# A change to a kernel

A Trainium2 kernel in raw Bass. Each change is traced through the code before it is run; then its result is given, and at the end why.

## The inputs

From the reference program:

~~~python
kernel_name = 'mk_gps_d1_gnn_r8_1d2c93'
~~~

The reference program's inputs, by name, type and shape:

~~~text
x: float32 [1250, 1024]
src: int32 [21250]
dst: int32 [21250]
edge_type_8: int32 [21250]
L0_gnn_weight: float32 [8, 1024, 1024]
L0_gnn_root: float32 [1024, 1024]
L0_gnn_bias: float32 [1024]
L0_gnn_w_gate: float32 [2048, 1024]
L0_gnn_b_gate: float32 [1024]
L0_mix_Wq: float32 [1024, 1024]
L0_mix_bq: float32 [1024]
L0_mix_Wk: float32 [1024, 1024]
L0_mix_bk: float32 [1024]
L0_mix_Wv: float32 [1024, 1024]
L0_mix_bv: float32 [1024]
L0_mix_Wo: float32 [1024, 1024]
L0_mix_bo: float32 [1024]
L0_mix_rf: float32 [256, 64]
L0_ffn_W_f: float32 [1024, 2048]
L0_ffn_b_f: float32 [1024]
L0_ffn_W_i: float32 [1024, 2048]
L0_ffn_b_i: float32 [1024]
L0_ffn_W_o: float32 [1024, 2048]
L0_ffn_b_o: float32 [1024]
L0_ffn_W_c: float32 [1024, 2048]
L0_ffn_b_c: float32 [1024]
~~~

## The kernel

This version passes the check below. Parts that the changes do not touch are left out, as marked.

~~~python
from contextlib import ExitStack
import numpy as np
import concourse.bass as bass
from concourse import mybir
F32 = mybir.dt.float32
F32R = mybir.dt.float32r
F16 = mybir.dt.float16
I32 = mybir.dt.int32
U32 = mybir.dt.uint32
ALU = mybir.AluOpType
ACT = mybir.ActivationFunctionType
AX = mybir.AxisListType
P = 128
N = 1250
D = 1024
R = 8
TT = 125
NT = N // TT
KB = D // P
HC = 512
NPAD = 1280
EP, EJ = 125, 180
NB = R * NT
CAP = 3
NC = NB * CAP
NH, HD, M = 16, 64, 256
EPS = 1e-5
SIZE = {F32: 4, F32R: 4, I32: 4, U32: 4, F16: 2}
MID = "Internal"
XS = 1024.0
NEG = -1e30
STEP_QK, STEP_TM, STEP_REL, STEP_GATE, STEP_WO, STEP_LSTM = 0, 4, 10, 26, 28, 30
def mm3(nc, out, a, b, first, last):
    nc.tensor.matmul(out, a[0], b[0], start=first, stop=False)
    nc.tensor.matmul(out, a[0], b[1], start=False, stop=False)
    return nc.tensor.matmul(out, a[1], b[0], start=False, stop=last)
class Chain:
    def __init__(self, eng, sem, base=0):
        self.eng, self.sem, self.base, self.n = eng, sem, base, 0
    def add(self, ins):
        ins.then_inc(self.sem, 1)
        self.n += 1
        return ins
    def wait(self):
        self.eng.wait_ge(self.sem, self.base + self.n)
    def link(self, ins):
        self.add(ins)
        self.wait()
class Memory:
    def __init__(self, nc):
        self.nc = nc
        self.base = (nc.sbuf_base + 63) // 64 * 64
        self.end = nc.sbuf_usable_end
        self.cursor = 0
    def at(self, name, shape, dt, offset):
        size = int(np.prod(shape[1:])) * SIZE[dt]
        assert self.base + offset + size <= self.end, (name, offset, size, self.end - self.base)
        return self.nc.alloc_sbuf_tensor_at(name, shape, dt, offset=self.base + offset)
    def next(self, name, shape, dt):
        t = self.at(name, shape, dt, self.cursor)
        self.cursor += (int(np.prod(shape[1:])) * SIZE[dt] + 31) // 32 * 32
        return t
def phase_project(nc, mem, io, keep):
# ... lines 64 to 67 left out
    x_all = mem.at("p_x_all", [TT, NT, D], F32, 3 * half)
    hl = [mem.at(f"p_hl{s}", [TT, 2 * D], F16, 3 * half + NT * D * 4 + s * D * 4) for s in range(2)]
# ... lines 70 to 76 left out
    CB = 5
    NCH = NB // CB
# ... lines 79 to 106 left out
    with ExitStack() as ctx:
        def sem(name):
            return ctx.enter_context(nc.semaphore("p_" + name))
        ring = ctx.enter_context(nc.psum_tensor("p_ring", [P, 4, HC], F32))
        ps_t = ctx.enter_context(nc.psum_tensor("p_ps_t", [P, 4, HC], F32))
# ... lines 112 to 119 left out
        xn_ready, h16_ready, l16_ready = sem("xn_ready"), sem("h16_ready"), sem("l16_ready")
        tr_done, xT_hi_ready, xT_lo_ready = sem("tr_done"), sem("xT_hi_ready"), sem("xT_lo_ready")
        xn_stored = sem("xn_stored")
        hl_stored = [sem(f"hl_stored{s}") for s in range(2)]
        gemm_done, qk_evac, tm_evac = sem("gemm_done"), sem("qk_evac"), sem("tm_evac")
        stored = [sem(f"stored{s}") for s in range(4)]
        pad_zero, pad_stored = sem("pad_zero"), sem("pad_stored")
        dve_step = sem("dve_step")
        tot_ready, base_ready, base_read = sem("tot_ready"), sem("base_ready"), sem("base_read")
        job_ready, job_used, table_done = sem("job_ready"), sem("job_used"), sem("table_done")
        block = ctx.enter_context(nc.Block())
        x_rows = io["x"].rearrange("(t p) d -> p t d", p=TT)
        xn_rows = io["xn"].rearrange("(t p) d -> p t d", p=TT)
        QK_CH = [(0, 4 * TT), (4 * TT, 4 * TT), (8 * TT, 2 * TT)]
        def turned(t):
            return ps_t[:, 2 * (t % 2):2 * (t % 2) + 2, 0:4 * TT].rearrange("p b (k t) -> p b k t", t=TT)
        @block.sync
        def _(sp):
            for i in range(NT // 2):
                sp.dma_start(x_all[:, 2 * i:2 * i + 2, :], x_rows[:, 2 * i:2 * i + 2, :]).then_inc(x_landed[i], 16)
                if i == 1:
                    sp.dma_start(raw[0][:, :, :], io["w"][0]).then_inc(w_landed[0], 16)
            for i in range(NT // 2):
                sp.wait_ge(xn_ready, 2 * i + 2)
                sp.dma_start(xn_rows[:, 2 * i:2 * i + 2, :], x_all[:, 2 * i:2 * i + 2, :]).then_inc(xn_stored, 16)
            sp.wait_ge(xn_stored, 16 * NT // 2)
            sp.wait_ge(xT_lo_ready, 4)
            sp.wait_ge(l16_ready, 4)
            for s in range(1, STEP_REL):
                if s >= 2:
                    sp.wait_ge(w_lo, 4 * (s - 1))
                sp.dma_start(raw[s % 2][:, :, :], io["w"][s]).then_inc(w_landed[s % 2], 16)
                if s >= STEP_TM:
                    m = s - STEP_TM
                    if m == 0:
                        sp.wait_ge(pad_stored, 48)
                    if m >= 2:
                        sp.wait_ge(tm_evac, 4 + NT * (m - 1))
                    sp.dma_start(bias_bc[m % 2][:, :], io["bias_tm"][m:m + 1, :].to_broadcast([TT, HC])
                                 ).then_inc(bias_landed[m % 2], 16)
        def split_hi(slot, sem_val):
            nc.scalar.wait_ge(w_landed[slot], sem_val)
            for c in range(4):
                nc.scalar.activation(whi[slot][:, 2 * c:2 * c + 2, :], raw[slot][:, 2 * c:2 * c + 2, :],
                                     ACT.Copy).then_inc(w_hi, 1)
        def split_lo_part(s, slot, c):
            nc.vector.wait_ge(w_hi, 4 * s + (c + 1))
            nc.vector.tensor_tensor(wlo[slot][:, 2 * c:2 * c + 2, :], raw[slot][:, 2 * c:2 * c + 2, :],
                                    whi[slot][:, 2 * c:2 * c + 2, :].bitcast(F32), ALU.subtract
                                    ).then_inc(w_lo, 1)
        def split_lo(s, slot):
            for c in range(4):
                split_lo_part(s, slot, c)
        @block.gpsimd
        def _(pool):
# ... lines 175 to 186 left out
                               pattern=[[-1, P]], channel_multiplier=1).then_inc(consts, 1)
            pool.affine_select(out=below[:, :], in_=below[:, :], compare_op=ALU.is_ge, fill=0.0, base=-1,
                               pattern=[[1, EP]], channel_multiplier=-1).then_inc(consts, 1)
            pool.wait_ge(pad_zero, 1)
            pad = NPAD - N
            pool.dma_start(io["qkT"].rearrange("(b p) t -> p b t", p=P)[:, :, N:NPAD],
                           pads[:, 0:2 * KB * pad].rearrange("p (b t) -> p b t", t=pad)).then_inc(pad_stored, 16)
            for c in range(2):
                pool.dma_start(io["tm"][N:NPAD, c * HC:(c + 1) * HC], pads[0:pad, :]).then_inc(pad_stored, 16)
            for t in range(NT):
                pool.wait_ge(l16_ready, t + 1)
                pool.dma_start(io["rows"][t * TT:(t + 1) * TT, :], hl[t % 2][:, :]).then_inc(hl_stored[t % 2], 16)
            with pool.Fori(0, 2) as m:
                for u in range(24):
                    h, c, dd = u // 12, u % 12 // 4, u % 4
                    c0, cn = QK_CH[c]
                    pool.wait_ge(qk_evac, 24 * m + (u + 5))
                    pool.dma_start(io["qkT"][bass.ds(m * D + (4 * h + dd) * P, P), c0:c0 + cn],
                                   stage[u % 4][:, 0:cn]).then_inc(stored[u % 4], 16)
            with pool.Fori(0, 3) as m:
                for u in range(2 * NT):
# ... lines 208 to 214 left out
        def _(act):
            act.dma_start(edges[:, :, :], io["edges"]).then_inc(edges_landed, 16)
            act.sem_inc(qk_evac, 4)
            def root(p):
                act.wait_ge(var_ready, p + 1)
                act.activation(std[:, 2 * p:2 * p + 2], mv[:, 2 * p:2 * p + 2, 1], ACT.Sqrt, bias=eps[:, :]
                               ).then_inc(std_ready, 1)
            def evacuate(m, u):
                c, dd = u % 12 // 4, u % 4
                cn = QK_CH[c][1]
                act.wait_ge(gemm_done, 24 * m + (u + 1))
                if 24 * m + u >= 4:
                    act.wait_ge(stored[u % 4], 16 * (6 * m + u // 4))
                act.activation(stage[u % 4][:, 0:cn], ring[:, u % 4, 0:cn], ACT.Identity,
                               bias=bias_qk[:, m, 4 * (u // 12) + dd:4 * (u // 12) + dd + 1]).then_inc(qk_evac, 1)
            root(0)
            for t in range(NT):
                if t % 2 == 0 and t + 2 < NT:
                    root(t // 2 + 1)
                act.wait_ge(xn_ready, t + 1)
                if t >= 2:
                    act.wait_ge(hl_stored[t % 2], 16 * (t // 2))
                act.activation(hl[t % 2][:, 0:D], x_all[:, t, :], ACT.Copy, scale=XS).then_inc(h16_ready, 1)
                act.wait_ge(tr_done, t + 1)
                act.activation(xT_hi[:, :, t * TT:(t + 1) * TT].rearrange("p (b k) t -> p b k t", b=2), turned(t),
                               ACT.Copy).then_inc(xT_hi_ready, 1)
                if t == 1:
                    split_hi(0, 16)
                if t == 4:
                    act.wait_ge(bqk_landed, 16)
                if t >= 5:
                    evacuate(0, t - 5)
            act.wait_ge(l16_ready, 8)
            act.wait_ge(xn_stored, 16 * NT // 2)
            split_hi(1, 16)
            for m in range(2):
                for h in range(2):
                    for v in range(12):
                        u = 12 * h + v
                        if 24 * m + u >= 5:
                            evacuate(m, u)
                    split_hi(h, 16 * m + 32)
            for s in range(STEP_TM + 2, STEP_REL):
                act.wait_ge(gemm_done, 48 + NT * (s - STEP_TM - 1))
                split_hi(s % 2, 16 * (s // 2 + 1))
        @block.vector
        def _(dve):
            dve.sem_inc(tm_evac, 4)
            ch = Chain(dve, dve_step)
            ch.add(dve.memset(eps[:, :], EPS))
            def statistics(p):
                dve.wait_ge(x_landed[p], 16)
                for t in (2 * p, 2 * p + 1):
                    for h in range(2):
                        ch.add(dve.bn_stats(stats[:, t, h, :], x_all[:, t, h * HC:(h + 1) * HC]))
                ch.wait()
                for t in (2 * p, 2 * p + 1):
                    last = dve.bn_aggr(mv[:, t, :], stats[:, t, :, :].rearrange("p a b -> p (a b)"))
                last.then_inc(var_ready, 1)
                dve.wait_ge(std_ready, p + 1)
                sl = slice(2 * p, 2 * p + 2)
                inverse_root(dve, ch, rstd[:, sl], std[:, sl], mv[:, sl, 1], EPS)
            def normalise(t):
                dve.tensor_scalar(x_all[:, t, :], x_all[:, t, :], mv[:, t, 0:1], rstd[:, t:t + 1],
                                  ALU.subtract, ALU.mult).then_inc(xn_ready, 1)
            statistics(0)
            normalise(0)
            for t in range(NT):
                if t % 2 == 0 and t + 2 < NT:
                    statistics(t // 2 + 1)
                if t + 1 < NT:
                    normalise(t + 1)
                dve.wait_ge(h16_ready, t + 1)
                dve.wait_ge(xn_ready, t + 1)
                dve.scalar_tensor_tensor(hl[t % 2][:, D:2 * D], x_all[:, t, :], XS, hl[t % 2][:, 0:D],
                                         ALU.mult, ALU.subtract).then_inc(l16_ready, 1)
                dve.wait_ge(xT_hi_ready, t + 1)
                sl = slice(t * TT, (t + 1) * TT)
                dve.tensor_tensor(xT_lo[:, :, sl].rearrange("p (b k) t -> p b k t", b=2), turned(t),
                                  xT_hi[:, :, sl].bitcast(F32).rearrange("p (b k) t -> p b k t", b=2),
                                  ALU.subtract).then_inc(xT_lo_ready, 1)
                if t == 1:
                    split_lo(0, 0)
            for s in range(2):
                dve.wait_ge(hl_stored[s], 16 * (NT // 2))
            split_lo(1, 1)
            dve.wait_ge(edges_landed, 16)
            dve.wait_ge(pconst, 2)
            srcf, dl, dl1, bkt, lo, hi, rank = (k[n] for n in ("srcf", "dl", "dl1", "bkt", "lo", "hi", "rank"))
            ch.link(dve.tensor_scalar(srcf[:, :], edges[:, 0, :], 0.0, float(N - 1), ALU.max, ALU.min))
            ch.add(dve.tensor_copy(dl[:, :], edges[:, 1, :]))
            ch.add(dve.tensor_copy(bkt[:, :], edges[:, 2, :]))
            ch.link(dve.memset(tmp[:, :], 0.0))
# ... lines 308 to 311 left out
            ch.add(dve.tensor_scalar(dl1[:, :], dl[:, :], 1.0, None, ALU.add))
            dve.wait_ge(xn_ready, NT)
            ch.add(dve.memset(reset[:, :, :], 1.0))
            ch.add(dve.memset(rank[:, :], 0.0))
            ch.wait()
            ch.link(dve.memset(reset[:, :, 0:1], 0.0))
            def one_hot_chunk(c):
                return dve.tensor_tensor(oh_c[:, :, :], bkt[:, :].unsqueeze(1).to_broadcast([EP, CB, EJ]),
                                         k["iota16"][0:EP, bass.ds(c * CB, CB)].unsqueeze(2).to_broadcast([EP, CB, EJ]),
                                         ALU.is_equal)
# ... lines 322 to 384 left out
        def _(pe):
            pe.wait_ge(consts, 2)
            def turn(t):
                pe.wait_ge(xn_ready, t + 1)
                if t >= 2:
                    pe.wait_ge(xT_lo_ready, t - 1)
                for kb in range(KB):
                    o = nc.tensor.transpose(ps_t[:, 2 * (t % 2) + kb // 4, (kb % 4) * TT:(kb % 4 + 1) * TT],
                                            x_all[:, t, kb * P:(kb + 1) * P], k["ident"][0:TT, 0:TT])
                o.then_inc(tr_done, 1)
# ... lines 395 to 422 left out
            def table(out, a, b, start=False, stop=False):
                return nc.tensor.matmul(out, a, b, start=start, stop=stop)
# ... lines 425 to 452 left out
def phase_attend(nc, mem, io, k):
    CH, G, NCK = P, 16, NPAD // P
    TG = CH // G
# ... lines 456 to 473 left out
    with ExitStack() as ctx:
        def sem(name):
            return ctx.enter_context(nc.semaphore("a_" + name))
        ps_f = ctx.enter_context(nc.psum_tensor("a_ps_f", [P, 2, HC], F32))
        ps_s = ctx.enter_context(nc.psum_tensor("a_ps_s", [P, 2, HC], F32))
        ps_t = ctx.enter_context(nc.psum_tensor("a_ps_t", [P, 2, HC], F32))
        ps_o = ctx.enter_context(nc.psum_tensor("a_ps_o", [P, 2, HC], F32))
# ... lines 481 to 496 left out
        def load_qk(sp, s, c):
            for j in range(2):
                sp.dma_start(qk[s][j][:, :, :], qk_rows[j][:, :, bass.ds(c * CH, CH)]).then_inc(landed[s][j], 16)
        def load_v(sp, s, c):
            for j in range(2):
                for t in range(TG):
                    sp.dma_start(v2[s][t::TG, :, j, :], v_rows[:, bass.ds(c * CH + t * G, G), :]).then_inc(landed[s][2 + j], 16)
# ... lines 504 to 511 left out
            def chunk(i, s, last):
                if not last:
                    sp.wait_ge(qk_lo_ready, 4 * i + (2 * s + 2))
                    load_qk(sp, s, 2 * i + (s + 2))
                    sp.wait_ge(o_done, 8 * i + (4 * s + 4 + 2))
                    load_v(sp, s, 2 * i + (s + 2))
                sp.wait_ge(o_evac, 8 * i + (4 * s + 4 + 2))
                sp.dma_start(att_rows[:, :, bass.ds((2 * i + s) * CH, CH)], att[s][:, :, :]
                             ).then_inc(att_stored[s], 16)
                sp.wait_ge(att_stored[s], 16 * i + 16)
                sp.sem_inc(att_free, 1)
# ... lines 523 to 530 left out
        def _(pool):
            def split_low(i, s):
                for j in range(2):
                    pool.wait_ge(qk_hi_ready, 4 * i + (2 * s + j + 1))
                    pool.tensor_tensor(qk_lo[s][j][:, :, :], qk[s][j][:, :, :], qk_hi[s][j][:, :, :].bitcast(F32),
                                       ALU.subtract).then_inc(qk_lo_ready, 1)
            pool.memset(mask[:, :], NEG).then_inc(mask_step, 1)
            for h in range(NH):
# ... lines 539 to 543 left out
            def chunk(i, s, last):
                for b in range(4):
                    pool.wait_ge(inv_ready, 8 * i + (4 * s + b + 1))
                    pool.tensor_tensor(prob[b][:, :, :], prob[b][:, :, :],
                                       sm[b % 2][:, :].unsqueeze(2).to_broadcast([P, 4, P]), ALU.mult
                                       ).then_inc(p_ready, 1)
                if not last:
                    split_low(i + 1, s)
# ... lines 552 to 558 left out
        UNITS = [(j, mh, kg, par) for j in range(2) for mh in range(2) for kg in range(2) for par in range(2)]
        @block.scalar
        def _(act):
# ... lines 562 to 564 left out
            act.wait_ge(rf_landed, 32)
            act.activation(rf_hi[:, :], rfT[:, :], ACT.Copy).then_inc(rf_hi_ready, 1)
            def split_high(i, s):
                for j in range(2):
                    act.wait_ge(landed[s][j], 16 * i + 16)
                    act.activation(qk_hi[s][j][:, :, :], qk[s][j][:, :, :], ACT.Copy).then_inc(qk_hi_ready, 1)
            def features(i, s, f0, f1):
                for f in range(f0, f1):
                    j, mh, kg, par = UNITS[f]
                    act.wait_ge(feat_done, 32 * i + (16 * s + f + 1))
                    out = feat[s][j][:, mh, :, :].rearrange("p (g i r) t -> p g r i t", g=2, r=2)[:, kg, par, :, :]
                    act.activation(out, ps_f[:, f % 2, :].rearrange("p (i t) -> p i t", i=4), ACT.Relu
                                   ).then_inc(feat_evac, 1)
            def chunk(i, s, last, peeled=False):
                def exponential(b):
                    act.wait_ge(msk_ready, 8 * i + (4 * s + b + 1))
                    act.wait_ge(t_done, 8 * i + (4 * s + b + 1))
                    act.activation(prob[b][:, :, :], msk[b][:, :, :], ACT.Exp, scale=HD ** -0.5
                                   ).then_inc(exp_done, 1)
                def transposed(b):
                    act.wait_ge(t_done, 8 * i + (4 * s + b + 1 + 4))
                    act.wait_ge(o_done, 8 * i + (4 * s + b + 1))
                    act.activation(probT[b % 2][:, :], ps_t[:, b % 2, :], ACT.Copy).then_inc(t_evac, 1)
                def next_features(f0, f1):
                    if not last:
                        features(i + s, 1 - s, f0, f1)
# ... lines 591 to 611 left out
        def _(dve):
            dve.sem_inc(s_read, 2)
            dve.sem_inc(o_evac, 2)
            dve.wait_ge(rf_hi_ready, 1)
            dve.tensor_tensor(rf_lo[:, :], rfT[:, :], rf_hi[:, :].bitcast(F32), ALU.subtract).then_inc(rf_lo_ready, 1)
            for j in range(2):
                dve.wait_ge(qk_hi_ready, j + 1)
                dve.tensor_tensor(qk_lo[0][j][:, :, :], qk[0][j][:, :, :], qk_hi[0][j][:, :, :].bitcast(F32),
                                  ALU.subtract).then_inc(qk_lo_ready, 1)
            dve.wait_ge(mask_step, NH + 1)
            def chunk(i, s):
                ch = Chain(dve, dve_step, base=(i * 2 + s) * 8)
                def shift(b):
                    dve.wait_ge(s_done, 8 * i + (4 * s + b + 1))
                    dve.wait_ge(exp_done, 8 * i + (4 * s + b + 1))
                    dve.tensor_tensor(msk[b][:, :, :], ps_s[:, b % 2, :].rearrange("p (g c) -> p g c", g=4),
                                      mask[:, :].unsqueeze(1).to_broadcast([P, 4, P]), ALU.add).then_inc(s_read, 1)
                    dve.wait_ge(s_read, 8 * i + (4 * s + b + 3))
                    ch.link(dve.reduce_max(mx[b % 2][:, :], msk[b][:, :, :], AX.X))
                    dve.tensor_tensor(msk[b][:, :, :], msk[b][:, :, :],
                                      mx[b % 2][:, :].unsqueeze(2).to_broadcast([P, 4, P]), ALU.subtract
                                      ).then_inc(msk_ready, 1)
                def total(b):
                    dve.wait_ge(exp_done, 8 * i + (4 * s + b + 1 + 4))
                    dve.wait_ge(p_ready, 8 * i + (4 * s + b + 1))
                    ch.link(dve.reduce_sum(sm[b % 2][:, :], prob[b][:, :, :], AX.X))
                    dve.reciprocal(sm[b % 2][:, :], sm[b % 2][:, :]).then_inc(inv_ready, 1)
# ... lines 639 to 666 left out
            def features(i, s, f0, f1):
                for f in range(f0, f1):
                    j, mh, kg, par = UNITS[f]
                    if f % 8 == 0:
                        pe.wait_ge(qk_lo_ready, 4 * i + (2 * s + f // 8 + 1))
                    pe.wait_ge(feat_evac, 32 * i + (16 * s + f + 1))
                    rows, cols, heads = slice(par * HD, (par + 1) * HD), slice(mh * P, (mh + 1) * P), slice(4 * kg, 4 * kg + 4)
                    mm3(nc, ps_f[:, f % 2, :], (rf_hi[rows, cols], rf_lo[rows, cols]),
                        tuple(part[s][j][rows, heads, :].rearrange("p a t -> p (a t)") for part in (qk_hi, qk_lo)),
                        True, True).then_inc(feat_done, 1)
            def chunk(i, s, last):
                pe.wait_ge(feat_evac, 32 * i + (16 * s + 16 + 2))
                def score(b):
                    pe.wait_ge(s_read, 8 * i + (4 * s + b + 1))
                    for n in range(4):
                        for mh in range(2):
                            qf, kf = (feat[s][j][:, mh, :, :].rearrange("p h t -> p (h t)")[:, 4 * b + n::G] for j in range(2))
                            o = nc.tensor.matmul(ps_s[:, b % 2, n * P:(n + 1) * P], qf, kf, start=(mh == 0), stop=(mh == 1))
                    o.then_inc(s_done, 1)
                def turn(b):
                    pe.wait_ge(p_ready, 8 * i + (4 * s + b + 3))
                    pe.wait_ge(t_evac, 8 * i + (4 * s + b + 1))
                    for n in range(4):
                        o = nc.tensor.transpose(ps_t[:, b % 2, n * P:(n + 1) * P], prob[b][:, n, :],
                                                k["ident"][:, :])
                    o.then_inc(t_done, 1)
                def weigh(b):
                    if b == 0:
                        for j in range(2):
                            pe.wait_ge(landed[s][2 + j], 16 * TG * i + 16 * TG)
                    pe.wait_ge(t_evac, 8 * i + (4 * s + b + 3))
                    pe.wait_ge(o_evac, 8 * i + (4 * s + b + 1))
                    for n in range(4):
                        o = nc.tensor.matmul(ps_o[:, b % 2, n * P:(n + 1) * P],
                                             v2[s][:, 4 * b + n, :, :].rearrange("p a d -> p (a d)"),
                                             probT[b % 2][:, n * P:(n + 1) * P], start=True, stop=True)
                    o.then_inc(o_done, 1)
                def next_features(f0, f1):
                    if not last:
                        features(i + s, 1 - s, f0, f1)
# ... lines 707 to 729 left out
def phase_relate(nc, mem, io, k):
# ... lines 731 to 738 left out
    rows = [mem.next("r_rows0", [P, CAP, 2 * D], F16)]
# ... lines 740 to 747 left out
    NW = NB + 2
    MAXR = -(-EP * EJ // (CAP * P))
    with ExitStack() as ctx:
        def sem(name):
            return ctx.enter_context(nc.semaphore("r_" + name))
        ring = ctx.enter_context(nc.psum_tensor("r_ring", [P, 4, HC], F32))
        ps_a = [ctx.enter_context(nc.psum_tensor(f"r_ps_a{s}", [P, 2, HC], F32)) for s in range(2)]
# ... lines 755 to 758 left out
        slots_ready, sums_done, hi_ready, lo_ready = sem("slots_ready"), sem("sums_done"), sem("hi_ready"), sem("lo_ready")
# ... lines 760 to 765 left out
        def rounds_of(eng):
            return eng.value_load(k["rounds"][0:1, 0:1], min_val=1, max_val=MAXR)
        @block.sync
        def _(sp):
            u_rows = io["tm"][NPAD:NPAD + N, :].rearrange("(t p) d -> p t d", p=TT)
            for g in range(NT // 2):
                sp.wait_ge(hi_ready, g + 1)
                sp.dma_start(u[:, 2 * g:2 * g + 2, :], u_rows[:, 2 * g:2 * g + 2, :]).then_inc(u_landed[g], 16)
            def load(r, h):
                sp.dma_start(raw[h][:, :, :].rearrange("p b n -> p (b n)"),
                             w_rows[bass.ds((STEP_REL + h) * P + r * 2 * P, P), :]).then_inc(w_landed[h], 16)
# ... lines 777 to 792 left out
            def gather(a, slot):
                pool.wait_ge(slots_ready, a + 1)
                pool.sem_inc(waited, 1)
                for c in range(CAP):
                    pool.indirect_dma_start(out=rows[slot][:, c, :], out_offset=None, in_=io["rows"],
                                            in_offset=bass.IndirectOffsetOnAxis(src[slot][:, c:c + 1], 0)
                                            ).then_inc(rows_landed[slot], 16)
# ... lines 800 to 804 left out
        def _(act):
            act.sem_inc(sums_done, 2)
            n = rounds_of(act)
            def high(a, g, slot):
                act.wait_ge(sums_done, a + 3)
                act.wait_ge(lo_ready, a + 1)
                act.wait_ge(gemm_done, g + 1)
                act.activation(sT_hi[slot][:, :].rearrange("p (b x) -> p b x", b=2), ps_a[slot][:, :, 0:4 * TT],
                               ACT.Copy, scale=1 / XS).then_inc(hi_ready, 1)
            with act.Fori(0, n) as rd:
                high(NW * rd, NB * rd, 0)
# ... lines 816 to 826 left out
        def _(dve):
# ... lines 828 to 831 left out
            def slots(a, col, slot):
                dve.wait_ge(sums_done, a + 1)
                for c in range(CAP):
                    dve.tensor_scalar(oh[slot][:, c, :], k["iota16"][:, 0:TT], k["slot_dst"][:, bass.ds(col + c, 1)],
                                      None, ALU.is_equal)
                dve.tensor_scalar(src[slot][:, :], k["slot_src"][:, bass.ds(col, CAP)], 0.0, None, ALU.add
                                  ).then_inc(slots_ready, 1)
            def low(a, slot):
                dve.wait_ge(hi_ready, a + 1)
                dve.scalar_tensor_tensor(sT_lo[slot][:, :].rearrange("p (b x) -> p b x", b=2),
                                         ps_a[slot][:, :, 0:4 * TT], 1 / XS,
                                         sT_hi[slot][:, :].bitcast(F32).rearrange("p (b x) -> p b x", b=2),
                                         ALU.mult, ALU.subtract).then_inc(lo_ready, 1)
            with dve.Fori(0, n) as rd:
                for a in range(2):
# ... lines 847 to 867 left out
                with dve.If(rd < n - 1):
                    ch = Chain(dve, dve_step, base=(4 + CAP - 2) * rd)
                    dve.wait_ge(sums_done, NW * rd + (NW + 2))
                    dve.wait_ge(lo_ready, NW * rd + (NW + 2))
                    ch.link(dve.tensor_scalar(k["rank"][:, :], k["rank"][:, :], float(-CAP * P), None, ALU.add))
                    slot_of_rank(dve, ch, k, tmp)
# ... lines 874 to 884 left out
        def _(pe):
# ... lines 886 to 889 left out
            def sums(a, landed, slot):
                pe.wait_ge(rows_landed[slot], landed)
                pe.wait_ge(slots_ready, a + 1)
                pe.wait_ge(lo_ready, a + 1)
                for kb in range(KB):
                    for c in range(CAP):
                        for part in range(2):
                            o = nc.tensor.matmul(ps_a[slot][:, kb // 4, (kb % 4) * TT:(kb % 4 + 1) * TT],
                                                 rows[slot][:, c, part * D + kb * P:part * D + (kb + 1) * P],
                                                 oh[slot][:, c, :], start=(c == 0 and part == 0),
                                                 stop=(c == CAP - 1 and part == 1))
                o.then_inc(sums_done, 1)
            LAND = 16 * CAP
            with pe.Fori(0, n) as rd:
                sums(NW * rd, LAND * (NW // 2) * rd + LAND, 0)
                with pe.Fori(0, R) as r:
                    for w in range(NT):
                        sums(NW * rd + NT * r + (w + 1),
                             LAND * (NW // 2) * rd + LAND * (NT // 2) * r + LAND * ((w + 1) // 2 + 1), (w + 1) % 2)
                        pe.wait_ge(lo_ready, NW * rd + NT * r + (w + 3))
                        pe.wait_ge(u_added, NB * rd + NT * r + (w + 1))
                        for h in range(2):
# ... lines 912 to 919 left out
                with pe.If(rd < n - 1):
                    pe.wait_ge(lo_ready, NW * rd + (NW + 2))
                    banks = [ps_a[0][:, s, 0:NC] for s in range(2)]
                    for b in banks:
# ... lines 924 to 934 left out
def phase_update(nc, mem, io, k):
# ... lines 936 to 941 left out
    aT_hi = [mem.next(f"g_aT_hi{s}", [P, KB * TT], F32R) for s in range(2)]
    aT_lo = [mem.next(f"g_aT_lo{s}", [P, KB * TT], F32R) for s in range(2)]
    attn = [mem.next(f"g_attn{s}", [P, KB, TT], F32) for s in range(2)]
# ... lines 945 to 953 left out
    with ExitStack() as ctx:
        def sem(name):
            return ctx.enter_context(nc.semaphore("g_" + name))
        ring = ctx.enter_context(nc.psum_tensor("g_ring", [P, 4, HC], F32))
        ps_t = [ctx.enter_context(nc.psum_tensor(f"g_ps_t{s}", [P, 2, HC], F32)) for s in range(2)]
# ... lines 959 to 962 left out
        turned, hi_ready, lo_ready = sem("turned"), sem("hi_ready"), sem("lo_ready")
# ... lines 964 to 967 left out
        GRP = (slice(0, NT // 2), slice(NT // 2, NT))
# ... lines 969 to 985 left out
        def _(pool):
            pool.dma_start(bo_bc[:, :], io["bo"].to_broadcast([TT, D])).then_inc(bo_landed, 16)
            def load_attn(t):
                if t >= 2:
                    pool.wait_ge(lo_ready, NT + t - 1)
                pool.dma_start(attn[t % 2][:, :, :], io["attnT"][:, t * TT:(t + 1) * TT]
                               .rearrange("(b p) t -> p b t", p=P)).then_inc(a_landed[t % 2], 16)
# ... lines 993 to 1007 left out
        def split_w_hi(act, m, h):
            act.wait_ge(w_landed[h], 16 * (m + 1))
            for c in range(4):
                act.activation(whi[h][:, 2 * c:2 * c + 2, :], raw[h][:, 2 * c:2 * c + 2, :], ACT.Copy).then_inc(w_hi, 1)
        def split_w_lo(dve, m, h):
            for c in range(4):
                dve.wait_ge(w_hi, 8 * m + 4 * h + c + 1)
                dve.tensor_tensor(wlo[h][:, 2 * c:2 * c + 2, :], raw[h][:, 2 * c:2 * c + 2, :],
                                  whi[h][:, 2 * c:2 * c + 2, :].bitcast(F32), ALU.subtract).then_inc(w_lo, 1)
        @block.scalar
        def _(act):
            def high(t):
                act.wait_ge(turned, t + 1)
                if t >= 2:
                    act.wait_ge(gemm_done, t - 1)
                act.activation(aT_hi[t % 2][:, :].rearrange("p (b x) -> p b x", b=2), ps_t[t % 2][:, :, 0:4 * TT],
                               ACT.Copy).then_inc(hi_ready, 1)
            high(0)
            split_w_hi(act, 0, 0)
# ... lines 1027 to 1034 left out
            def high_attn(t):
                act.wait_ge(a_landed[t % 2], 16 * (t // 2 + 1))
                act.wait_ge(gemm_done, NT + t - 1)
                act.activation(aT_hi[t % 2][:, :], attn[t % 2][:, :, :].rearrange("p b t -> p (b t)"), ACT.Copy
                               ).then_inc(hi_ready, 1)
            high_attn(0)
            act.wait_ge(half_done, 1)
# ... lines 1042 to 1044 left out
            split_w_hi(act, 1, 1)
            def root(g):
                act.wait_ge(var_ready, g + 1)
                act.activation(std[:, GRP[g]], mv[:, GRP[g], 1], ACT.Sqrt, bias=eps[:, :]).then_inc(std_ready, 1)
# ... lines 1049 to 1052 left out
            root(1)
        @block.vector
        def _(dve):
            ch = Chain(dve, dve_step)
            def low(t):
                dve.wait_ge(hi_ready, t + 1)
                dve.tensor_tensor(aT_lo[t % 2][:, :].rearrange("p (b x) -> p b x", b=2), ps_t[t % 2][:, :, 0:4 * TT],
                                  aT_hi[t % 2][:, :].bitcast(F32).rearrange("p (b x) -> p b x", b=2), ALU.subtract
                                  ).then_inc(lo_ready, 1)
            low(0)
            split_w_lo(dve, 0, 0)
            low(1)
            split_w_lo(dve, 0, 1)
            for t in range(NT):
                if 1 <= t < NT - 1:
                    low(t + 1)
                for j in range(3):
                    dve.wait_ge(t_landed[t % 2][j], 16 * (t // 2 + 1))
                dve.wait_ge(tanh_ready, t + 1)
                ch.add(dve.tensor_tensor(th[t % 2][:, :], th[t % 2][:, :], xn_t[t % 2][:, :], ALU.subtract))
                dve.wait_ge(gemm_done, t + 1)
                z = z0_t[t % 2][:, :].rearrange("p (b x) -> p b x", b=2)
                dve.tensor_tensor(z, ring[0:TT, 2 * (t % 2):2 * (t % 2) + 2, :], z, ALU.add).then_inc(ring_read, 1)
                dve.wait_ge(ring_read, t + 1)
                ch.link(dve.tensor_tensor(th[t % 2][:, :], th[t % 2][:, :], z0_t[t % 2][:, :], ALU.mult))
                dve.wait_ge(xx_step, 2 * t + 2)
                dve.tensor_tensor(u[:, t, :], th[t % 2][:, :], xx_t[t % 2][:, :], ALU.add).then_inc(tiles_used, 1)
            def low_attn(t):
                dve.wait_ge(hi_ready, NT + t + 1)
                dve.tensor_tensor(aT_lo[t % 2][:, :], attn[t % 2][:, :, :].rearrange("p b t -> p (b t)"),
                                  aT_hi[t % 2][:, :].bitcast(F32), ALU.subtract).then_inc(lo_ready, 1)
            def variances(g):
                ch.wait()
                for t in range(NT)[GRP[g]]:
                    o = dve.bn_aggr(mv[:, t, :], stats[:, t, :, :].rearrange("p a b -> p (a b)"))
                o.then_inc(var_ready, 1)
            def inverse_roots(g):
                dve.wait_ge(std_ready, g + 1)
                inverse_root(dve, ch, rstd[:, GRP[g]], std[:, GRP[g]], mv[:, GRP[g], 1], EPS)
            low_attn(0)
            split_w_lo(dve, 1, 0)
            low_attn(1)
            split_w_lo(dve, 1, 1)
            dve.wait_ge(tiles_used, NT)
            ch.link(dve.memset(eps[:, :], EPS))
            for t in range(NT):
                if 1 <= t < NT - 1:
                    low_attn(t + 1)
                dve.wait_ge(gemm_done, NT + t + 1)
                ut = u[:, t, :].rearrange("p (b x) -> p b x", b=2)
# ... lines 1103 to 1116 left out
        def _(pe):
            def turn(t):
                if t >= 2:
                    pe.wait_ge(lo_ready, t - 1)
                for kb in range(KB):
                    o = nc.tensor.transpose(ps_t[t % 2][:, kb // 4, (kb % 4) * TT:(kb % 4 + 1) * TT],
                                            u[:, t, kb * P:(kb + 1) * P], k["ident"][0:TT, 0:TT])
                o.then_inc(turned, 1)
            def gemm(t, m):
                pe.wait_ge(lo_ready, NT * m + t + 1)
                if NT * m + t >= 2:
                    if m == 0:
# ... lines 1129 to 1150 left out
def phase_ffn(nc, mem, io, k):
# ... lines 1152 to 1167 left out
    STEPS = 6
    with ExitStack() as ctx:
        def sem(name):
            return ctx.enter_context(nc.semaphore("f_" + name))
        ring = ctx.enter_context(nc.psum_tensor("f_ring", [P, 4, HC], F32))
        ps_t = [ctx.enter_context(nc.psum_tensor(f"f_ps_t{s}", [P, 2, HC], F32)) for s in range(2)]
# ... lines 1174 to 1177 left out
        y_ready, turned, hi_ready, lo_ready = sem("y_ready"), sem("turned"), sem("hi_ready"), sem("lo_ready")
# ... lines 1179 to 1185 left out
            def load(q):
                if q >= 1:
                    sp.wait_ge(w_lo, 4 * q)
                    sp.dma_start(raw[:, :, :], io["w"][STEP_LSTM + q]).then_inc(w_landed, 16)
                if q >= 2:
                    sp.wait_ge(pre_ready, NT * (q - 1))
                sp.dma_start(bias[q % 2][:, :], io["bias_lstm"][q:q + 1, :].to_broadcast([TT, HC])
                             ).then_inc(bias_landed[q % 2], 16)
# ... lines 1194 to 1203 left out
        def slot_of(v):
            return (NT * (3 * (v // NT) + 2) + v % NT) % 4
        def stores_before(v):
            return sum(1 for w in range(v) if slot_of(w) == slot_of(v))
        def store(pool, v):
            c, t = divmod(v, NT)
            pool.wait_ge(out_ready, v + 1)
            pool.dma_start(io["out"][t * TT:(t + 1) * TT, c * HC:(c + 1) * HC], pre[slot_of(v)][:, :]
                           ).then_inc(out_stored[slot_of(v)], 16)
# ... lines 1213 to 1228 left out
        def split_w_hi(act, q):
            act.wait_ge(w_landed, 16 * (q + 1))
            if q >= 2:
                act.wait_ge(gemm_done, NT * (q - 1))
            for c in range(4):
                act.activation(whi[q % 2][:, 2 * c:2 * c + 2, :], raw[:, 2 * c:2 * c + 2, :], ACT.Copy).then_inc(w_hi, 1)
        def split_w_lo(dve, q):
            for c in range(4):
                dve.wait_ge(w_hi, 4 * q + c + 1)
                dve.tensor_tensor(wlo[q % 2][:, 2 * c:2 * c + 2, :], raw[:, 2 * c:2 * c + 2, :],
                                  whi[q % 2][:, 2 * c:2 * c + 2, :].bitcast(F32), ALU.subtract).then_inc(w_lo, 1)
        @block.scalar
        def _(act):
            split_w_hi(act, 0)
            def high(t):
                act.wait_ge(turned, t + 1)
                act.activation(yT_hi[:, :, t * TT:(t + 1) * TT].rearrange("p (b k) t -> p b k t", b=2),
                               ps_t[t % 2][:, :, 0:4 * TT].rearrange("p b (k t) -> p b k t", t=TT), ACT.Copy
                               ).then_inc(hi_ready, 1)
            high(0)
            for q in range(STEPS):
# ... lines 1250 to 1267 left out
        def _(dve):
            ch = Chain(dve, dve_step)
            split_w_lo(dve, 0)
            def normalise(t):
                dve.wait_ge(x2_landed[t % 2], 16 * (t // 2))
                dve.tensor_scalar(y[t % 2][:, :], y[t % 2][:, :], mv[:, t, 0:1], rstd[:, t:t + 1],
                                  ALU.subtract, ALU.mult).then_inc(y_ready, 1)
            def low(t):
                dve.wait_ge(hi_ready, t + 1)
                sl = slice(t * TT, (t + 1) * TT)
                dve.tensor_tensor(yT_lo[:, :, sl].rearrange("p (b k) t -> p b k t", b=2),
                                  ps_t[t % 2][:, :, 0:4 * TT].rearrange("p b (k t) -> p b k t", t=TT),
                                  yT_hi[:, :, sl].bitcast(F32).rearrange("p (b k) t -> p b k t", b=2), ALU.subtract
                                  ).then_inc(lo_ready, 1)
            def finish(n):
                q, t = divmod(n, NT)
                c, gate = divmod(q, 3)
                dve.wait_ge(gate_ready, n + 1)
                if gate == 1:
                    dve.tensor_tensor(cell[:, t, :], cell[:, t, :], pre[n % 4][:, :], ALU.mult).then_inc(cell_ready, 1)
                elif gate == 2:
                    ch.link(dve.tensor_tensor(pre[n % 4][:, :], pre[n % 4][:, :], cell[:, t, :], ALU.mult))
                    dve.wait_ge(h_landed[t % 2], 16 * (NT // 2 * c + t // 2 + 1))
                    dve.tensor_tensor(pre[n % 4][:, :], pre[n % 4][:, :], x2h[t % 2][:, :], ALU.add
                                      ).then_inc(out_ready, 1)
# ... lines 1293 to 1325 left out
        def _(pe):
            def turn(t):
                if t >= 2:
                    pe.wait_ge(y_ready, t - 1)
                    pe.wait_ge(lo_ready, t - 1)
                for kb in range(KB):
                    o = nc.tensor.transpose(ps_t[t % 2][:, kb // 4, (kb % 4) * TT:(kb % 4 + 1) * TT],
                                            y[t % 2][:, kb * P:(kb + 1) * P], k["ident"][0:TT, 0:TT])
                o.then_inc(turned, 1)
            turn(0)
            for q in range(STEPS):
                for t in range(NT):
# ... lines 1338 to 1340 left out
                    if q == 0:
                        pe.wait_ge(lo_ready, t + 1)
                    if n >= 4:
                        pe.wait_ge(pre_ready, n - 3)
# ... lines 1345 to 1350 left out
                    o.then_inc(gemm_done, 1)
def inverse_root(dve, ch, out, root, var, eps):
    ch.link(dve.reciprocal(out[:, :], root[:, :]))
    ch.link(dve.tensor_tensor(root[:, :], out[:, :], out[:, :], ALU.mult))
    ch.link(dve.scalar_tensor_tensor(root[:, :], var, eps, root[:, :], ALU.add, ALU.mult))
    ch.link(dve.tensor_scalar(root[:, :], root[:, :], -0.5, 1.5, ALU.mult, ALU.add))
    ch.link(dve.tensor_tensor(out[:, :], out[:, :], root[:, :], ALU.mult))
def slot_of_rank(dve, ch, k, tmp):
    ch.link(dve.tensor_scalar(tmp[:, :], k["rank"][:, :], float(P), None, ALU.is_ge))
    for c in range(2, CAP):
        ch.link(dve.scalar_tensor_tensor(tmp[:, :], k["rank"][:, :], float(c * P), tmp[:, :], ALU.is_ge, ALU.add))
    ch.add(dve.scalar_tensor_tensor(k["lo"][:, :], tmp[:, :], float(-P), k["rank"][:, :], ALU.mult, ALU.add))
    ch.link(dve.scalar_tensor_tensor(k["hi"][:, :], k["bkt"][:, :], float(CAP), tmp[:, :], ALU.mult, ALU.add))
def one_hots(dve, k, out, j):
    i16 = k["iota16"]
    col = {n: k[n][:, bass.ds(j, 1)] for n in ("lo", "hi", "srcf", "dl1", "dl", "bkt")}
    dve.tensor_scalar(out[:, 0:128], i16[0:EP, 0:128], col["lo"], col["srcf"], ALU.is_equal, ALU.mult)
    dve.tensor_scalar(out[:, 128:256], i16[0:EP, 0:128], col["lo"], col["dl1"], ALU.is_equal, ALU.mult)
    dve.tensor_scalar(out[:, 256:256 + NC], i16[0:EP, 0:NC], col["hi"], None, ALU.is_equal)
    dve.tensor_scalar(out[:, 496:496 + TT], i16[0:EP, 0:TT], col["dl"], None, ALU.is_equal)
    return dve.tensor_scalar(out[:, 622:622 + NB], i16[0:EP, 0:NB], col["bkt"], None, ALU.is_equal)
def table_products(nc, j, ps_src, ps_dst, ps_cnt):
    hi = j[:, 256:256 + NC]
    nc.tensor.matmul(ps_src[0:P, 0:NC], j[:, 0:128], hi, start=False, stop=False)
    o = nc.tensor.matmul(ps_dst[0:P, 0:NC], j[:, 128:256], hi, start=False, stop=False)
    if ps_cnt is not None:
        o = nc.tensor.matmul(ps_cnt[0:TT, 0:NB], j[:, 496:496 + TT], j[:, 622:622 + NB], start=False, stop=False)
    return o
def read_table(dve, k, ps_src, ps_dst):
    dve.tensor_copy(k["slot_src"][:, 0:NC], ps_src[:, 0:NC])
    dve.memset(k["slot_src"][:, NC:NC + 2 * CAP], 0.0)
    dve.tensor_scalar(k["slot_dst"][:, 0:NC], ps_dst[:, 0:NC], 1.0, None, ALU.subtract)
    return dve.memset(k["slot_dst"][:, NC:NC + 2 * CAP], -1.0)
# ... lines 1384 to 1404 left out
def build(nc, io):
    mem = Memory(nc)
    keep = kept_tensors(mem)
    with ExitStack() as ctx:
        for name in ("rel_landed", "gate_landed"):
            keep[name] = [ctx.enter_context(nc.semaphore(f"{name}{h}")) for h in range(2)]
        keep["x2_stored"] = ctx.enter_context(nc.semaphore("x2_stored"))
        keep["lstm_landed"] = ctx.enter_context(nc.semaphore("lstm_landed"))
# ... lines 1413 to 1417 left out
def kernel(**inputs):
# ... lines 1419 to 1423 left out
    def halves(w):
        return w.reshape(KB, P, 2, HC).transpose(2, 1, 0, 3)
# ... lines 1426 to 1449 left out
    io, arrays = {}, {}
    for n, v in host.items():
        arrays["in_" + n] = v
        io[n] = nc.dram_tensor("in_" + n, v.shape, _mybir.dt.from_np(v.dtype), kind="ExternalInput").ap()
    for n, shape, dt in (("qkT", (2 * D, NPAD), F32), ("tm", (3 * NPAD, D), F32), ("rows", (N, 2 * D), F16),
                         ("xn", (N, D), F32), ("attnT", (D, NPAD), F32), ("x2", (N, D), F32)):
        io[n] = nc.dram_tensor("mid_" + n, shape, dt, kind=MID).ap()
    io["out"] = nc.dram_tensor("out_0_dram", (N, D), F32, kind="ExternalOutput").ap()
# ... lines 1458 to 1461 left out
~~~

## The check

Each version is built for the chip and then run in the instruction-level simulator with its race detector on. The run must end, and the outputs must be finite and agree with the reference within bounds. A version can fail by a data race, a semaphore race, a deadlock, NaN or inf, wrong values, a read of memory that it has not written, or a refusal by the build. The simulator fills memory that was never written with NaN and refuses most reads of bytes that still belong to an earlier tile.

## Change 1, to the kernel above

~~~diff
--- before.py
+++ after.py
@@ -131,6 +131,7 @@
         x_rows = io["x"].rearrange("(t p) d -> p t d", p=TT)
         xn_rows = io["xn"].rearrange("(t p) d -> p t d", p=TT)
         QK_CH = [(0, 4 * TT), (4 * TT, 4 * TT), (8 * TT, 2 * TT)]
+        ROOT_AFTER = {1: 1, 4: 2, 5: 3, 7: 4}
         def turned(t):
             return ps_t[:, 2 * (t % 2):2 * (t % 2) + 2, 0:4 * TT].rearrange("p b (k t) -> p b k t", t=TT)
         @block.sync
@@ -229,21 +230,24 @@
                                bias=bias_qk[:, m, 4 * (u // 12) + dd:4 * (u // 12) + dd + 1]).then_inc(qk_evac, 1)
             root(0)
             for t in range(NT):
-                if t % 2 == 0 and t + 2 < NT:
-                    root(t // 2 + 1)
-                act.wait_ge(xn_ready, t + 1)
-                if t >= 2:
-                    act.wait_ge(hl_stored[t % 2], 16 * (t // 2))
-                act.activation(hl[t % 2][:, 0:D], x_all[:, t, :], ACT.Copy, scale=XS).then_inc(h16_ready, 1)
+                if t in ROOT_AFTER:
+                    root(ROOT_AFTER[t])
                 act.wait_ge(tr_done, t + 1)
                 act.activation(xT_hi[:, :, t * TT:(t + 1) * TT].rearrange("p (b k) t -> p b k t", b=2), turned(t),
                                ACT.Copy).then_inc(xT_hi_ready, 1)
-                if t == 1:
+                if t == 3:
                     split_hi(0, 16)
                 if t == 4:
                     act.wait_ge(bqk_landed, 16)
                 if t >= 5:
                     evacuate(0, t - 5)
+            for t in range(NT):
+                act.wait_ge(xn_ready, t + 1)
+                if t >= 2:
+                    act.wait_ge(hl_stored[t % 2], 16 * (t // 2))
+                act.activation(hl[t % 2][:, 0:D], x_all[:, t, :], ACT.Copy, scale=XS).then_inc(h16_ready, 1)
+                if t % 2 == 1:
+                    evacuate(0, 5 + t // 2)
             act.wait_ge(l16_ready, 8)
             act.wait_ge(xn_stored, 16 * NT // 2)
             split_hi(1, 16)
@@ -251,7 +255,7 @@
                 for h in range(2):
                     for v in range(12):
                         u = 12 * h + v
-                        if 24 * m + u >= 5:
+                        if 24 * m + u >= 10:
                             evacuate(m, u)
                     split_hi(h, 16 * m + 32)
             for s in range(STEP_TM + 2, STEP_REL):
@@ -277,24 +281,34 @@
             def normalise(t):
                 dve.tensor_scalar(x_all[:, t, :], x_all[:, t, :], mv[:, t, 0:1], rstd[:, t:t + 1],
                                   ALU.subtract, ALU.mult).then_inc(xn_ready, 1)
-            statistics(0)
-            normalise(0)
-            for t in range(NT):
-                if t % 2 == 0 and t + 2 < NT:
-                    statistics(t // 2 + 1)
-                if t + 1 < NT:
-                    normalise(t + 1)
-                dve.wait_ge(h16_ready, t + 1)
-                dve.wait_ge(xn_ready, t + 1)
-                dve.scalar_tensor_tensor(hl[t % 2][:, D:2 * D], x_all[:, t, :], XS, hl[t % 2][:, 0:D],
-                                         ALU.mult, ALU.subtract).then_inc(l16_ready, 1)
+            def low(t):
                 dve.wait_ge(xT_hi_ready, t + 1)
                 sl = slice(t * TT, (t + 1) * TT)
                 dve.tensor_tensor(xT_lo[:, :, sl].rearrange("p (b k) t -> p b k t", b=2), turned(t),
                                   xT_hi[:, :, sl].bitcast(F32).rearrange("p (b k) t -> p b k t", b=2),
                                   ALU.subtract).then_inc(xT_lo_ready, 1)
-                if t == 1:
+            statistics(0)
+            normalise(0)
+            normalise(1)
+            low(0)
+            for t in (1, 5, 7):
+                if t == 5:
+                    low(3)
                     split_lo(0, 0)
+                    statistics(2)
+                    normalise(4)
+                    normalise(5)
+                    low(4)
+                statistics((t + 1) // 2)
+                normalise(t + 1)
+                low(t)
+                normalise(t + 2)
+                low(t + 1)
+            low(9)
+            for t in range(NT):
+                dve.wait_ge(h16_ready, t + 1)
+                dve.scalar_tensor_tensor(hl[t % 2][:, D:2 * D], x_all[:, t, :], XS, hl[t % 2][:, 0:D],
+                                         ALU.mult, ALU.subtract).then_inc(l16_ready, 1)
             for s in range(2):
                 dve.wait_ge(hl_stored[s], 16 * (NT // 2))
             split_lo(1, 1)
@@ -1059,6 +1073,10 @@
                 dve.tensor_tensor(aT_lo[t % 2][:, :].rearrange("p (b x) -> p b x", b=2), ps_t[t % 2][:, :, 0:4 * TT],
                                   aT_hi[t % 2][:, :].bitcast(F32).rearrange("p (b x) -> p b x", b=2), ALU.subtract
                                   ).then_inc(lo_ready, 1)
+            def low_attn(t):
+                dve.wait_ge(hi_ready, NT + t + 1)
+                dve.tensor_tensor(aT_lo[t % 2][:, :], attn[t % 2][:, :, :].rearrange("p b t -> p (b t)"),
+                                  aT_hi[t % 2][:, :].bitcast(F32), ALU.subtract).then_inc(lo_ready, 1)
             low(0)
             split_w_lo(dve, 0, 0)
             low(1)
@@ -1068,6 +1086,9 @@
                     low(t + 1)
                 for j in range(3):
                     dve.wait_ge(t_landed[t % 2][j], 16 * (t // 2 + 1))
+                if t == NT - 1:
+                    low_attn(0)
+                    split_w_lo(dve, 1, 0)
                 dve.wait_ge(tanh_ready, t + 1)
                 ch.add(dve.tensor_tensor(th[t % 2][:, :], th[t % 2][:, :], xn_t[t % 2][:, :], ALU.subtract))
                 dve.wait_ge(gemm_done, t + 1)
@@ -1077,10 +1098,6 @@
                 ch.link(dve.tensor_tensor(th[t % 2][:, :], th[t % 2][:, :], z0_t[t % 2][:, :], ALU.mult))
                 dve.wait_ge(xx_step, 2 * t + 2)
                 dve.tensor_tensor(u[:, t, :], th[t % 2][:, :], xx_t[t % 2][:, :], ALU.add).then_inc(tiles_used, 1)
-            def low_attn(t):
-                dve.wait_ge(hi_ready, NT + t + 1)
-                dve.tensor_tensor(aT_lo[t % 2][:, :], attn[t % 2][:, :, :].rearrange("p b t -> p (b t)"),
-                                  aT_hi[t % 2][:, :].bitcast(F32), ALU.subtract).then_inc(lo_ready, 1)
             def variances(g):
                 ch.wait()
                 for t in range(NT)[GRP[g]]:
@@ -1089,8 +1106,6 @@
             def inverse_roots(g):
                 dve.wait_ge(std_ready, g + 1)
                 inverse_root(dve, ch, rstd[:, GRP[g]], std[:, GRP[g]], mv[:, GRP[g], 1], EPS)
-            low_attn(0)
-            split_w_lo(dve, 1, 0)
             low_attn(1)
             split_w_lo(dve, 1, 1)
             dve.wait_ge(tiles_used, NT)
~~~

### Trace

1. The hunks in order.
 - Project, `ROOT_AFTER = {1: 1, 4: 2, 5: 3, 7: 4}`: a table for the scalar queue.
 - Scalar: the h16 writes of `hl` leave the main loop for a second loop; `root` calls move; `split_hi(0, 16)` goes from t=1 to t=3; five `evacuate` calls move in; the later guard becomes `>= 10`.
 - Vector: `low(t)` is factored out; statistics, normalise and low are reordered by hand; the l16 writes form a final loop; `split_lo(0, 0)` moves.
 - Update: `low_attn` is defined earlier; `low_attn(0)` and `split_w_lo(dve, 1, 0)` move inside t = NT-1, before the `tanh_ready` wait.

2. Vector order, expanded. `statistics(0)`, n0, n1, low0. t=1: statistics(1), n2, low1, n3, low2. t=5: low3, split_lo(0,0), statistics(2), n4, n5, low4, statistics(3), n6, low5, n7, low6. t=7: statistics(4), n8, low7, n9, low8. Then low9. Every tile is normalised once and in order 0..9, so `xn_ready` = t+1 still names tile t. Lows run 0..9 in order, and statistics 0..4 in order.

3. Do the scalar and vector queues wait on each other for ever? Scalar: root0; t=0: hi0; t=1: root1, hi1; t=2: hi2; t=3: hi3, split_hi(0); t=4: root2, hi4; t=5: root3, hi5, evacuate 0; t=6: hi6, evacuate 1; t=7: root4, hi7, evacuate 2; t=8: hi8, evacuate 3; t=9: hi9, evacuate 4.
 - statistics(0) needs root0, which is first. n0, n1; low0 needs hi0, which needs `tr_done` 1, which needs n0. Fine.
 - statistics(1) sets `var_ready` 2 and waits `std_ready` 2, from root1 before hi1; root1 follows hi0 only. Fine.
 - low1 needs hi1: turn(1) needs n1. low2 needs hi2: turn(2) needs n2 and `xT_lo_ready` 1. Fine.
 - low3 needs hi3: turn(3) needs n3 and `xT_lo_ready` 2 (low1). Fine.
 - split_lo(0,0) needs `w_hi` 1..4 from split_hi at t=3, after hi3. Fine.
 - statistics(2) needs root2, after split_hi. n4, n5; low4 needs hi4: turn(4) needs n4 and `xT_lo_ready` 3. Fine.
 - statistics(3) needs root3, before hi5, after hi4. n6; low5 needs hi5, needing n5 and low3. After hi5 scalar meets evacuate 0.

4. Does evacuate(0,0) at t=5 block? It waits `gemm_done` 1. Before the change it ran at the same t=5, and there too statistics(3) and normalise(6) had come before low(5). Unit 0 covers columns 0 to 499, so tiles 0..3, the weight step 0 and `w_lo` 4. Those are low0..3 and split_lo(0,0), all before statistics(2). The tensor queue order of turns and unit 0 lies in omitted lines. If turn(6) precedes unit 0 there, it needs n6 and `xT_lo_ready` 5 (low4): both are reached before low5, and low5 depends only on hi5, already issued. n7, then low6 needs hi6, after evacuate 0. If unit 0 came after turn(7), that would need n7 and low5, both ahead of low6. Unit 0 after turn(8) would need low6 and hang; in the passing version evacuate 0 preceded hi6 too, so turn(8), which needs low6, could not precede unit 0. So that placement is excluded.

5. evacuate 1 after hi6 and before root4. Vector after low6 enters statistics(4), which waits `std_ready` 5 from root4, at t=7 after evacuate 1. Could unit 1 wait for turn(8), which needs n8? In the earlier version root4 was taken at t=6, before evacuate 1, and hi7 followed evacuate 1. There vector at t=6 ran statistics(4), n7, then low6, low7 after hi7; n8 came at t=7, after l16(6) and low6 but before low(7). So turn(8) needed n8 and `xT_lo_ready` 7 (low6), available there without hi7. Thus in the earlier version unit 1 could legally follow turn(8); now n8 needs root4, which follows evacuate 1. Would unit 1 follow turn(8)? The tensor lines are omitted. Unit 0 must precede turn(8). A pattern of one unit after each turn from some tile on would put unit t-5 near turn(t) or turn(t+1); the scalar loop pairs hi(t) with evacuate t-5. With turn(t+1) ahead of unit t-5: unit 0 follows turn(6), unit 1 follows turn(7), unit 2 follows turn(8). turn(7) needs n7 and low5, both before low6. That is safe. With turn(t+2): unit 0 follows turn(7), unit 1 turn(8). turn(8) needs n8, blocked by root4 behind evacuate 1: a hang. The hand table puts root4 ahead of evacuate 2, which agrees with a one-turn lookahead. Left open by the omitted lines.

6. evacuate 2 at t=7 after hi7: turn(8) needs n8, which needs root4, already issued, and low6 done. Fine. turn(9) needs n9 and low7; n9 follows low7, which needs hi7, issued. Fine. evacuate 3: units 3 and 4 lie in chunk 0 or chunk 1; unit 4 is c=1, columns 500 to 999, tiles 4..7, all split by low7. evacuate 4 waits `stored[0]` 16, from the pool.

7. Pool order: the pool issues all ten `rows` stores, each after `l16_ready` t+1, before any `qkT` store from `stage`. Evacuate 4 is the one with 24*m+u = 4, so it waits `stored[0] >= 16`. `if 24 * m + u >= 4: act.wait_ge(stored[u % 4], 16 * (6 * m + u // 4))`, u=4: 16. That increment comes from the pool's u=0 store, after `pool.wait_ge(l16_ready, 10)`. Previously evacuate(0, 4) at t=9 followed h16(9), so l16(9) could proceed and the pool finish. Now evacuate 4 sits in the first loop, before any h16 is issued. l16(0) waits `h16_ready` 1, which scalar posts only after evacuate 4. Does anything printed prevent this?

8. Is the `rows` loop really ahead of the qk stores on one queue? The text in `block.gpsimd` reads: `for t in range(NT): pool.wait_ge(l16_ready, t + 1) ... pool.dma_start(io["rows"]...)`, then `with pool.Fori(0, 2) as m:` with `stored[u % 4]`. Both print unbroken, with no hunk touching them. Other increments of `stored[0]`: the later token-major loop is also pool and later still. An early credit on `stored` would be needed; `act.sem_inc(qk_evac, 4)` credits another semaphore, and omitted lines after the sync or vector text could hold one, but the value 16 per four-unit round for u=4 matches exactly one store (u=0), so no credit is implied. A credit would let stage slot 0 be overwritten before its store.

9. The cycle: scalar in evacuate(0,4) waits `stored[0]` 16; pool waits `l16_ready` 1; vector, after low9, waits `h16_ready` 1; scalar's h16 loop follows evacuate(0,4). All three queues stand still. The second loop would also have put evacuate 5..8 among h16s, with the same dependence: evacuate(0,5) after h16(1) needs `stored[1]`, behind l16(9).

10. Update, briefly. `low_attn(0)` waits `hi_ready` NT+1, posted by `high_attn(0)`, after `gemm_done` NT-1, and after omitted scalar lines. If the scalar posts tanh for tile 9 after that, ordering still works, since the tanh wait follows. `split_w_lo(dve, 1, 0)` waits `w_hi` 9..12, and the printed scalar code has `high_attn(0)` then `half_done` 1; the split of m=1, h=0 is omitted. Overwriting `aT_lo[0]` needs tile 8's gemm done, which the scalar's wait on `gemm_done` 9 gives through `hi_ready`. This stays open and is met later than step 9.

11. Weighing. The cycle in step 9 depends only on printed waits and in-order queues, is the same on every schedule, and comes before any attend or update code. Reordered buffers raise no earlier fault: the transposes and the h16 writes wait on `xn_ready`, and the vector's l16 reads of `hl` and the x tiles wait on `h16_ready`. The forecast is a hang in the project phase.

Verdict before the run: it deadlocks (chance of passing: 4 in 100).

### Result

The version deadlocked.

~~~text
DeadlockException: Deadlock detected!
simulate(): machine quiescent with 53 timeline(s) still parked — deadlock:
  core 0 I-1001: parked on SemWait { wait: SyncWait { sync_type: semaphore, id: 124, ant_name: Some("p_h16_ready"), wait_mode: sem_ge_imm, wait_value: Some(1), wait_reg: None }, receive_overhead_ns: 7 }
  core 0 I-127: parked on SemWait { wait: SyncWait { sync_type: semaphore, id: 125, ant_name: Some("p_l16_ready"), wait_mode: sem_ge_imm, wait_value: Some(4), wait_reg: None }, receive_overhead_ns: 0 }
  core 0 I-175: parked on SemWait { wait: SyncWait { sync_type: semaphore, id: 125, ant_name: Some("p_l16_ready"), wait_mode: sem_ge_imm, wait_value: Some(1), wait_reg: None }, receive_overhead_ns: 8 }
[cut]
~~~

## Trying a fix

Step 9 found it: `p_h16_ready` 1 is the vector's wait after `low(9)`, `p_l16_ready` 1 the pool's, and 4 the sync queue's; the message is cut before any scalar line. Units 4 to 9 must follow the whole `h16_ready` loop, including the interleaved calls step 9 also named.

~~~diff
--- before.py
+++ after.py
@@ -240,5 +240,5 @@
                 if t == 4:
                     act.wait_ge(bqk_landed, 16)
-                if t >= 5:
+                if 5 <= t < 9:
                     evacuate(0, t - 5)
             for t in range(NT):
@@ -247,6 +247,5 @@
                     act.wait_ge(hl_stored[t % 2], 16 * (t // 2))
                 act.activation(hl[t % 2][:, 0:D], x_all[:, t, :], ACT.Copy, scale=XS).then_inc(h16_ready, 1)
-                if t % 2 == 1:
-                    evacuate(0, 5 + t // 2)
+            evacuate(0, 4)
             act.wait_ge(l16_ready, 8)
             act.wait_ge(xn_stored, 16 * NT // 2)
@@ -256,5 +255,5 @@
                     for v in range(12):
                         u = 12 * h + v
-                        if 24 * m + u >= 10:
+                        if 24 * m + u >= 5:
                             evacuate(m, u)
                     split_hi(h, 16 * m + 32)
~~~

Units 0 to 3 wait on no `stored` semaphore. All ten `h16_ready` increments now precede unit 4, so vector and pool can finish the rows before `stored[0]` reaches 16. Guard `>= 5` issues each remaining unit once. Reaching the vector's `h16_ready` wait implies `low(9)`, so the root placement left open in step 5 did not block. The remaining risk is the update phase, where omitted scalar lines decide whether the early `low_attn(0)` and split can proceed. Chance of passing: 86 in 100.

The patched version passed the check.

The run confirms that the cycle is gone and that the update hunk passes in the simulator; no chip ran it. The patch cures the fault and keeps the reordering, but gives up unit 4 in the first loop and units 5 to 9 among the h16 writes. The cause's "must follow" holds only while the pool issues `io["rows"]` before its qk stores; moving those row stores to another queue is another place to mend.

## Why change 1 failed

The deciding rule is that a wait can be met only if its increment does not depend on work placed after that wait in the same queue. It comes from the code's waits plus per-queue program order; the Trainium skill's page on PSUM calls the scalar and vector queues strict FIFO. In the passing kernel h16(9) preceded evacuate 4 on the scalar queue, so the pool could finish its ten stores. A chip would hang too (not run).

The trace in hindsight. The forecast was right, and by the real cause: steps 7 to 9 decided it, and they hold. The vector engine reached its l16 loop, so low9 completed; that settles the doubt of step 5, since no hang came at root4 or an early unit. Step 8's dismissal of an early credit on `stored` was an inference partly over left-out lines, and the deadlock fits it. Steps 4 to 6 rested on left-out tensor lines. Step 10's open doubt in the update phase is not reached by the failing run; the patched version keeps those lines, and the check found nothing there.

To carry over. When work is moved later on one queue, follow every wait now ahead of it through the other queues' program order: a DMA queue that does two jobs in sequence can tie a buffer-free wait to the work just postponed.
